# A change to a kernel

A Trainium2 kernel in raw Bass. Each change is traced through the code before it is run; then its result is given, and at the end why.

## The inputs

From the reference program:

~~~python
kernel_name = 'mk_decoder_postln_d2_seqx_r4_4b9cbd'
~~~

The reference program's inputs, by name, type and shape:

~~~text
x: float32 [8, 256, 256]
ctx_768: float32 [8, 77, 192]
L0_attn_Wq: float32 [256, 256]
L0_attn_Wk: float32 [256, 256]
L0_attn_Wv: float32 [256, 512]
L0_attn_Wg: float32 [256, 512]
L0_attn_gk_w1: float32 [256, 16]
L0_attn_gk_w2: float32 [16, 256]
L0_attn_gk_b2: float32 [256]
L0_attn_g_norm_w: float32 [128]
L0_attn_Wo: float32 [512, 256]
L0_xattn_Wq: float32 [256, 256]
L0_xattn_bq: float32 [256]
L0_xattn_Wkv: float32 [512, 192]
L0_xattn_bkv: float32 [512]
L0_xattn_Wo: float32 [256, 256]
L0_xattn_bo: float32 [256]
L0_ffn_Wg: float32 [256, 8]
L0_ffn_W1: float32 [8, 256, 512]
L0_ffn_W2: float32 [8, 256, 512]
L0_ffn_W3: float32 [8, 512, 256]
L1_attn_Wq: float32 [256, 256]
L1_attn_bq: float32 [256]
L1_attn_Wk: float32 [256, 256]
L1_attn_bk: float32 [256]
L1_attn_Wv: float32 [256, 256]
L1_attn_bv: float32 [256]
L1_attn_Wo: float32 [256, 256]
L1_attn_bo: float32 [256]
L1_xattn_Wq: float32 [256, 256]
L1_xattn_bq: float32 [256]
L1_xattn_Wk: float32 [192, 256]
L1_xattn_bk: float32 [256]
L1_xattn_Wv: float32 [192, 256]
L1_xattn_bv: float32 [256]
L1_xattn_Wo: float32 [256, 256]
L1_xattn_bo: float32 [256]
L1_ffn_gate_w: float32 [8, 256]
L1_ffn_w1: float32 [8, 256, 256]
L1_ffn_b1: float32 [8, 256]
L1_ffn_w2: float32 [8, 256, 256]
L1_ffn_b2: float32 [8, 256]
~~~

## The kernel

This version passes the check below. Parts that the changes do not touch are left out, as marked.

~~~python
from contextlib import ExitStack
import numpy as np
import concourse.bass as bass
from concourse import mybir
F32 = mybir.dt.float32
F32R = mybir.dt.float32r
I32 = mybir.dt.int32
BF16 = mybir.dt.bfloat16
ALU = mybir.AluOpType
ACT = mybir.ActivationFunctionType
AX = mybir.AxisListType
P = 128
B, L, D = 8, 256, 256
NT = L // P
KC = D // P
TILES = B * NT
PAIRS = B // 2
M, DC = 77, 192
# ... lines 19 to 24 left out
H, DH = 16, 16
RT = 4
G = H // RT
# ... lines 28 to 30 left out
TILES0 = (2 * TILES * P + E * (P - 1)) // P
CAP = int(1.25 * B * L / E)
ROOM = B * L
PICKS = 2 * B * L
EARLY = TILES - 2 * NT
WBUFS = 3
XBUFS = 4
SURE = -(-(2 * EARLY * P - E * (P - 1)) // P)
TILES1 = E * CAP // P
PAIR1 = 2 * CAP // P
# ... lines 41 to 46 stand in the diff
class Attn:
    def __init__(self, name, before, every, selfattn, clip):
        self.name, self.before, self.every, self.selfattn, self.clip = name, before, every, selfattn, clip
        self.keys = P if selfattn else M
        self.key_tiles = NT if selfattn else 1
        self.nk = self.keys * self.key_tiles
        self.score_units = G if selfattn else NT
        self.exp_units = G if selfattn else KC
    def at(self, n):
        return self.before + self.every * n
    def scores_at(self, n):
        if self is X0:
            return NT * n
        return NT * PAIRS + (G + NT) * n + (0 if self.selfattn else G)
    def exps_at(self, n):
        if self is X0:
            return KC * n
        return KC * PAIRS + (G + KC) * n + (0 if self.selfattn else G)
X0 = Attn("x0", 0, 1, False, False)
S1 = Attn("s1", PAIRS, 2, True, False)
X1 = Attn("x1", PAIRS + 1, 2, False, True)
# ... lines 68 to 76 left out
def cross_stages(c, clip):
    out = [("k", c), ("kz", c), ("v", c), ("va", c), ("turn", c), ("xinT", c), ("q", c), ("qe", c), ("xb", c)]
    for t in range(NT):
        out += [("scores", c, t), ("max", c, t)]
    out += [("split", c), ("nmT", c), ("nmTe", c)]
    for k in range(KC):
        out.append(("ST", c, k))
        if clip:
            out += [("clip", c, k), ("shift", c, k), ("exp", c, k)]
        else:
            out.append(("exp", c, k))
    return out + after_probs(c)
# ... lines 89 to 100 left out
def self_head(c):
    return [(n, c) for n in ("turn", "xinT", "k", "kz", "q", "qe", "v", "va")]
def lockstep(n, stages):
    return [(s, p, n) for s in stages for p in range(2)]
def with_extra(n, stages, extra):
    out = []
    for s in stages:
        out += lockstep(n, [s]) + [(e, 0, n) for e in extra.get(s[0], [])]
    return out
def first_layer():
    out = lockstep(0, [("g_keys",), ("g_low",), ("g_decay",), ("g_z",)])
    for n in range(PAIRS):
        last = n + 1 == PAIRS
        out += with_extra(n, [(s,) for s in ("g_sp", "g_wv", "g_vs", "g_sums", "g_dec", "g_wg", "g_th", "g_scal", "g_gate", "g_gw",
                                             "g_sc", "g_mask", "g_mix", "g_sq", "g_y", "g_rms", "g_nd")],
                          {"g_sp": [("choose",)], "g_mix": [("count",)], "g_y": [("counts",), ("rank",)]} if last else
                          {"g_dec": [("clear",)]} if n == 1 else {})
# ... lines 118 to 125 stand in the diff
        if n + 1 < PAIRS:
            out += lockstep(n + 1, [("g_decay",), ("g_z",)])
        out += lockstep(n, [("o_route",), ("o_logits",), ("store",)])
    return out
def second_layer(n):
# ... lines 131 to 151 stand in the diff
def play(order, stages):
    for (name, *of), p, n in order:
        if name in stages:
            stages[name](p, n, *of)
def build_program(nc, dram, out, early0, sent0, sent1, outs0, outs1):
    with ExitStack() as ctx:
        def sb(name, shape, dt=F32):
            return ctx.enter_context(nc.sbuf_tensor("sb_" + name, shape, dt))
        sems = {}
        def S(name):
            if name not in sems:
                sems[name] = ctx.enter_context(nc.semaphore(name))
            return sems[name]
# ... lines 165 to 167 left out
        headrow = sb("headrow", [P, G, P], BF16)
        identb = sb("identb", [P, P], BF16)
        winmask = sb("winmask", [P, 2, P], BF16)
        tiebreak = sb("tiebreak", [P, TILES, E])
# ... lines 172 to 176 left out
        reset_early = sb("reset_early", [P, E * EARLY])
        reset_late = sb("reset_late", [P, E * (TILES - EARLY)])
        tile_start = sb("tile_start", [P, TILES])
        tile_no = sb("tile_no", [P, TILES0])
        base = sb("base", [P, 2, E])
        limit = sb("limit", [P, E])
# ... lines 183 to 193 stand in the diff
        wts = sb("wts", [P, 2, TILES])
        hot = sb("hot", [P, 2, TILES, E])
        rt = sb("rt", [P, TILES, E])
        masked = sb("masked", [P, TILES, E])
        rank = sb("rank", [P, E * TILES])
        part = sb("part", [P, E * TILES])
        top = sb("top", [P, 8, TILES])
# ... lines 201 to 204 left out
        counts = sb("counts", [P, 2 * E * EARLY])
        keep = sb("keep", [P, 2, TILES])
        slot = sb("slot", [P, 2, TILES])
        place_at = sb("place_at", [P, 2, 2, TILES])
        slot_i = sb("slot_i", [P, 2, TILES], I32)
        owned = sb("owned", [P, TILES0, E])
        table = sb("table", [P, 2, TILES0])
        table_i = sb("table_i", [P, TILES0], I32)
# ... lines 213 to 218 stand in the diff
        WREG = 8192
        wreg = sb("wreg", [P, WREG])
        def view(t, off, dims, rows=P):
            v = t[0:rows, off:off + int(np.prod(dims))]
            if len(dims) == 2:
                v = v.rearrange("p (a b) -> p a b", a=dims[0])
            if len(dims) == 3:
                v = v.rearrange("p (a b c) -> p a b c", a=dims[0], b=dims[1])
            return v
        def place(t, off, end, items):
            got = {}
            for name, dims in items:
                got[name] = view(t, off, dims)
                off += int(np.prod(dims))
            assert off <= end, (off, end)
            return got
        def attn_items(n):
            return [(f"{n}_{w}", (KC, D)) for w in ("wq", "wk")] + [(f"{n}_{w}", (KC, D)) for w in ("wv", "wo")] + \
# ... lines 237 to 243 left out
        COMMON, REGION = 5120, 10752
        arena = sb("arena", [P, 2 * (COMMON + REGION)])
# ... lines 246 to 266 left out
            b["va"] = sb(f"va{p}", [P, NT, H, 2 * DH])
# ... lines 268 to 271 left out
        for k in range(WBUFS):
            w0t.append(type("Weights", (), place(arena, COMMON + 3072 * k, COMMON + REGION, [
                ("all", (3072,)), ])))
            w0t[k].w1, w0t[k].w2, w0t[k].w3 = (view(arena, COMMON + 3072 * k + o, d) for o, d in
                                               ((0, (KC, FH)), (1024, (KC, FH)), (2048, (MC, D))))
        x0t = [sb(f"x0t{k}", [P, D]) for k in range(XBUFS)]
        y0t = [view(arena, 2 * COMMON + REGION + D * k, (D,)) for k in range(XBUFS)]
        for p in range(2):
            o = 2 * COMMON + REGION + D * XBUFS + 1536 * p
            slots0.append(type("Slots", (), place(arena, o, o + 1536, [("xT", (KC, P)), ("sil", (FH,)), ("hT", (MC, P))])))
        x1t, y1t = view(arena, 0, (TILES1, D)), view(arena, TILES1 * D, (TILES1, D))
        xT1 = view(arena, 2 * TILES1 * D, (KC, TILES1 * P))
        o = 3 * TILES1 * D
        for k in range(XBUFS):
            experts1.append(type("Expert", (), place(arena, o, o + 1282, [("w1", (KC, D)), ("w2", (KC, D)), ("b1", (KC,)), ("b2", (D,))])))
            o += 1282
        hid1 = [view(arena, o + KC * CAP * k, (KC, CAP)) for k in range(2)]
# ... lines 289 to 300 stand in the diff
        def halves(ap):
            return ap.rearrange("p (a b) -> p a b", a=2)
        def chunks128(ap):
            return ap.rearrange("p (a b) -> p a b", b=P)
        block = ctx.enter_context(nc.Block())
        def load_weight(eng, n, signal):
            src = dram[n]
            dst = W.get(n, always.get(n))
            if n[-2:] in ("bv", "bo") or n == "a_gn":
                src = src.broadcast_to([P, src.shape[1]])
            if n in ("x0_wk", "x0_wv", "x1_wk", "x1_wv"):
                for k in range(KC):
                    eng.dma_start(dst[0:CC, k, :], src[k * CC:(k + 1) * CC, :]).then_inc(S(signal), 16)
            else:
                eng.dma_start(dst, src).then_inc(S(signal), 16)
# ... lines 316 to 320 left out
        order0 = first_layer()
# ... lines 322 to 328 left out
        def tiles_of(e, gathered):
            first = PAIR1 * (e // 2)
# ... lines 331 to 335 left out
        def parts_of(e):
            out, at = [], 0
            while at < CAP:
                row = CAP * e + at
# ... lines 340 to 349 left out
        def _(sp):
# ... lines 351 to 364 left out
            def send(p, n, layer):
                tile = 4 * n + 2 * p
                sp.wait_ge(S("store"), B * layer + 2 * n + p + 1)
                late = layer or n + 1 == PAIRS
                for rows in (sent1,) if layer else (sent0,) if late else (early0, sent0):
                    to = rows[2 * P * tile:2 * P * (tile + NT), :].rearrange("(t k p) d -> p t k d", p=P, k=2)
# ... lines 371 to 373 left out
            for n in range(1, PAIRS):
                for p in range(2):
                    sp.wait_ge(S(f"h_kv{p}"), 2 * X0.at(n))
# ... lines 377 to 380 left out
            def load_weights(j):
                sp.wait_ge(S("table"), 2 if j >= SURE else 1)
# ... lines 383 to 385 left out
            sp.wait_ge(S("h_res0"), X0.at(PAIRS))
            sp.wait_ge(S("placed"), 1)
# ... lines 388 to 398 left out
            def fetch(p, n):
                first = 2 * L * (2 * n + p)
                sp.dma_start(bufs[p].yg, outs0[first:first + 2 * L, :].rearrange("(t k p) d -> p t k d", p=P, k=2)
                             ).then_inc(S(f"fetched{p}"), 16)
            for k in range(XBUFS):
                sp.wait_ge(S(f"t_out{k}"), 16 * len(range(k, TILES0, XBUFS)))
# ... lines 405 to 408 left out
            for n in range(1, PAIRS):
                for p in range(2):
                    sp.wait_ge(S(f"a_res{p}"), PAIRS + n)
                    fetch(p, n)
                for p in range(2):
                    sp.wait_ge(S(f"h_kv{p}"), 2 * (X1.at(n - 1) + 1))
# ... lines 415 to 419 left out
            for p in range(2):
                sp.wait_ge(S(f"logits{p}"), 2 * PAIRS)
# ... lines 422 to 433 left out
            sp.wait_ge(S("e_out"), 16 * TILES1)
# ... lines 435 to 443 left out
        def _(act):
# ... lines 445 to 467 left out
            def exp(p, n, c, u):
                b = bufs[p]
                act.wait_ge(S(f"h_ST{p}"), c.exps_at(n) + u + 1)
                if c.selfattn:
                    src, dst = bank(p, 0, RT).rearrange("p r k -> p (r k)"), b.PT[:, u, :]
                else:
                    src = bank(p, 0, RT)[0:M].rearrange("p r (g q) -> p g r q", g=2)
                    dst = b.PT[0:M, 2 * u:2 * u + 2, 0:RT * L].rearrange("p g (r q) -> p g r q", r=RT)
                nc.scalar.activation(dst, src, ACT.Exp).then_inc(S(f"h_PT{p}"), 1)
# ... lines 477 to 479 left out
            def onT(p, n, c):
                act.wait_ge(S(f"h_onT_done{p}"), c.at(n) + 1)
                nc.scalar.activation(bufs[p].onT, halves(bank(p, 2)), ACT.Copy).then_inc(S(f"h_onT{p}"), 1)
# ... lines 483 to 530 left out
            stages = {"xinT": xinT, "qe": queries, "nmTe": shifts, "exp": exp, "OT": heads, "onT": onT, "o_T": out_T, "o_logits": out_logits,
# ... lines 532 to 538 left out
            def picks(nth, placed):
                act.wait_ge(S("placed"), placed)
                nc.scalar.activation(raw[:, :], ps[:, 0, 0:P], ACT.Copy).then_inc(S("raw"), 1)
# ... lines 542 to 552 left out
            def outputs0(j):
                act.wait_ge(S("t_y"), j + 1)
                if j >= XBUFS:
                    act.wait_ge(S(f"t_out{j % XBUFS}"), 16 * (j // XBUFS))
                nc.scalar.activation(y0t[j % XBUFS], bank(1, 3)[:, 0:D], ACT.Copy).then_inc(S("t_ys"), 1)
# ... lines 558 to 572 left out
            for e in range(E):
                b = experts1[e % XBUFS]
                act.wait_ge(S(f"t_w{e % XBUFS}"), weights_at(e))
                if e > 1:
                    act.wait_ge(S("e_y"), e - 1)
                for m in range(KC):
                    act.wait_ge(S("e_u"), KC * e + m + 1)
                    nc.scalar.activation(hid1[e % 2][:, m, :], ps[:, 2 + m, 0:CAP], ACT.Silu, bias=b.b1[:, m:m + 1]).then_inc(S("e_h"), 1)
# ... lines 581 to 588 left out
        def _(dve):
# ... lines 590 to 600 left out
            def scale_bias(names, signal):
                for k, n in enumerate(names):
                    ins = v.tensor_scalar(W[n], W[n], QSCALE, None, ALU.mult)
                ins.then_inc(S(signal), 1)
# ... lines 605 to 607 left out
            v.tensor_scalar(W["a_gn"], W["a_gn"], 0.5, None, ALU.mult).then_inc(S("rescaled"), 1)
            def layernorm(n, p, k, src):
# ... lines 610 to 612 left out
                v.bn_stats(b.st1, src[:, 1, :]).then_inc(S(f"{n}_moments{p}"), 1)
# ... lines 614 to 618 left out
                v.tensor_scalar(b.var, b.mv[:, :, 1], EPS, None, ALU.add).then_inc(S(f"{n}_moments{p}"), 1)
# ... lines 620 to 626 left out
            def keys(p, n, c):
                b = bufs[p]
                dve.wait_ge(S(f"h_kv{p}"), 2 * c.at(n) + 1)
                kz = keys_of(c, p)
# ... lines 631 to 654 left out
            def split(p, n, c):
# ... lines 656 to 662 left out
                v.tensor_copy(b.nmb[:, :, 0:G], nm).then_inc(S(f"h_nm{p}"), 1)
                dve.wait_ge(S(f"h_nm{p}"), c.at(n) + 1)
                v.tensor_tensor(b.nmb[:, :, G:2 * G], nm, b.nmb[:, :, 0:G], ALU.subtract).then_inc(S(f"h_nmb{p}"), 1)
# ... lines 666 to 669 left out
            def norm(p, n, c):
# ... lines 671 to 675 left out
                v.tensor_tensor(b.on.rearrange("p t (h x) -> p t h x", h=H), o[:, :, :, 0:DH],
                                b.rec.unsqueeze(3).broadcast_to([P, NT, H, DH]), ALU.mult).then_inc(S(f"h_on{p}"), 1)
            def residual(p, n, c):
# ... lines 679 to 681 left out
                v.tensor_tensor(b.res, halves(bank(p, 3)), b.xb, ALU.add).then_inc(S(f"h_res{p}"), 1)
                layernorm("h", p, c.at(n), b.res)
            def final(p, n, c):
                normalise("h", p, c.at(n), bufs[p].res, bufs[p].xB if c.selfattn else bufs[p].xo)
            def gla_gate(p, n):
                b = bufs[p]
                dve.wait_ge(S(f"gla_act{p}"), GLA_ACT.done("th", n))
                v.scalar_tensor_tensor(out=b.gw, in0=b.th, scalar=1.0, in1=bank(p, 2, 2), op0=ALU.add,
                                       op1=ALU.mult).then_inc(S(f"gla_dve{p}"), 1)
# ... lines 691 to 696 left out
            def sums(p, n):
# ... lines 698 to 705 left out
                dve.wait_ge(S(f"gla_dve{p}"), GLA_DVE.done("G", n))
# ... lines 707 to 711 left out
            def scaled(p, n):
# ... lines 713 to 715 left out
                v.scalar_tensor_tensor(out=b.qd, in0=halves(bank(p, 0)), scalar=GDK ** -0.5, in1=b.Eq,
                                       op0=ALU.mult, op1=ALU.mult).then_inc(S(f"gla_dve{p}"), 1)
# ... lines 718 to 722 left out
            def mask(p, n):
                b = bufs[p]
                dve.wait_ge(S(f"gla_pe{p}"), GLA_PE.done("A", n))
                v.tensor_tensor(b.AT.rearrange("p (h a) s -> p h (a s)", h=GH), bank(p, 0, 4)[:, :, 0:3 * P],
                                causal[:, :, :].rearrange("p a s -> p (a s)").unsqueeze(1).broadcast_to([P, GH, 3 * P]),
                                ALU.mult).then_inc(S(f"gla_dve{p}"), 1)
            def gated(p, n):
                b = bufs[p]
                dve.wait_ge(S(f"gla_act{p}"), GLA_ACT.done("sq", n))
                v.tensor_reduce(b.ms, b.sq.rearrange("p t (h d) -> p (t h) d", h=GH), axis=AX.X, op=ALU.add).then_inc(S(f"gla_dve{p}"), 1)
                dve.wait_ge(S(f"gla_dve{p}"), GLA_DVE.done("ms", n))
                v.tensor_scalar(b.ms, b.ms, EPS, None, ALU.add).then_inc(S(f"gla_dve{p}"), 1)
                dve.wait_ge(S(f"gla_pool{p}"), GLA_POOL.done("gatew", n))
                v.tensor_tensor(b.y, bank(p, 0, 2), b.gw, ALU.mult).then_inc(S(f"gla_dve{p}"), 1)
            def gla_residual(p, n):
                b = bufs[p]
                dve.wait_ge(S(f"gla_pe{p}"), GLA_PE.done("wo", n))
                v.tensor_tensor(b.res, halves(bank(p, 3)), b.xtok, ALU.add).then_inc(S(f"a_res{p}"), 1)
# ... lines 741 to 758 left out
            stages = {"kz": keys, "va": values, "max": maxima, "split": split, "clip": clip, "norm": norm, "res": residual, "final": final,
# ... lines 760 to 762 left out
            def link(ins):
                chain[0] += 1
                ins.then_inc(S("router_chain"), 1)
                dve.wait_ge(S("router_chain"), chain[0])
# ... lines 767 to 770 left out
            def choose(first, last):
# ... lines 772 to 774 left out
                src = logits[:, t, :]
                for k in range(2):
# ... lines 777 to 782 left out
                    if k == 0:
                        link(v.scalar_tensor_tensor(out=masked[:, t, :], in0=hot[:, 0, t], scalar=-BIG, in1=logits[:, t, :],
                                                    op0=ALU.mult, op1=ALU.add))
                        src = masked[:, t, :]
                v.tensor_tensor(masked[:, t, :], hot[:, 0, t], hot[:, 1, t], ALU.add).then_inc(S("chosen"), 1)
            def ranks(first, last, nth, before, total):
# ... lines 789 to 809 left out
                v.tensor_tensor(place_at[:, 0, :, t], slot[:, :, t], place_at[:, 1, :, t], ALU.subtract).then_inc(S("ranked"), 1)
                dve.wait_ge(S("ranked"), nth)
# ... lines 812 to 817 left out
            def owners(first, last, cum, nth, skipped):
                n = last - first
                mine, row, own, no = table[:, 0, 0:n], table[:, 1, 0:n], owned[:, 0:n, :], tile_no[:, 0:n]
# ... lines 821 to 824 left out
                v.tensor_scalar(table_i[:, first:last], mine, float(E - 1), None, ALU.min).then_inc(S("table"), 1)
                dve.wait_ge(S("table"), nth)
# ... lines 827 to 829 left out
                if skipped is not None:
                    link(v.tensor_scalar(row, row, skipped, None, ALU.add))
                link(v.tensor_scalar(perm[:, first:last], row, row_no[:, 0:1], None, ALU.is_equal))
            def table_early():
                link(v.scalar_tensor_tensor(out=cnt[:, 0, :], in0=start[:, 1, :], scalar=float(1 - P), in1=base[:, 0, :],
                                            op0=ALU.add, op1=ALU.subtract))
                tiles_full(cnt[:, 0, :])
                link(v.tensor_tensor_scan(cnt[:, 2, :], ones[:, 0:E], cnt[:, 1, :], 0.0, ALU.mult, ALU.add))
                link(v.tensor_scalar(sure[:, 1:E + 1], cnt[:, 2, :], float(SURE), None, ALU.min))
                link(v.tensor_tensor(whole[:, 0:E], sure[:, 1:E + 1], sure[:, 0:E], ALU.subtract))
                link(v.tensor_tensor(cnt[:, 3, :], stride[:, :], whole[:, 0:E], ALU.subtract))
                owners(0, SURE, sure[:, 1:E + 1], 1, None)
            def table_late():
                tokens(0)
                tiles_full(cnt[:, 0, :])
                link(v.tensor_tensor(cnt[:, 1, :], cnt[:, 1, :], whole[:, 0:E], ALU.subtract))
                link(v.tensor_tensor_scan(cnt[:, 2, :], ones[:, 0:E], cnt[:, 1, :], 0.0, ALU.mult, ALU.add))
                link(v.tensor_tensor(cnt[:, 3, :], whole[:, 1:E + 1], whole[:, 0:E], ALU.subtract))
                link(v.tensor_tensor(cnt[:, 3, :], cnt[:, 3, :], cnt[:, 1, :], ALU.subtract))
                link(v.tensor_tensor(cnt[:, 3, :], cnt[:, 3, :], stride[:, :], ALU.add))
# ... lines 850 to 865 stand in the diff
                                ).then_inc(S("top2"), 1)
                dve.wait_ge(S("exp2"), nth)
                if over_all:
                    link(v.tensor_reduce(top[:, 6, :], rt[:, :, :], axis=AX.X, op=ALU.add))
                else:
                    link(v.tensor_scalar(top[:, 6, :], top[:, 5, :], 1.0, None, ALU.add))
                link(v.reciprocal(wts[:, 0, :], top[:, 6, :]))
                link(v.tensor_tensor(wts[:, 1, :], top[:, 5, :], wts[:, 0, :], ALU.mult))
            def drop():
                pt = view(part, 0, (E, TILES))
                link(v.tensor_scalar(cnt[:, 1, :], cnt[:, 0, :], float(CAP), None, ALU.is_le))
                for k in range(2):
                    link(v.tensor_tensor(pt, by_expert(hot[:, k]), over(cnt[:, 1, :], TILES), ALU.mult))
                    link(v.tensor_reduce(keep[:, k, :], pt.rearrange("p e t -> p t e"), axis=AX.X, op=ALU.add))
                link(v.tensor_tensor(wts[:, :, :], wts[:, :, :], keep[:, :, :], ALU.mult))
            def choose_early(p, n, layer):
                for q in range(2):
                    dve.wait_ge(S(f"logits{q}"), (layer + 1) * PAIRS - 1)
                choose(0, EARLY)
            def counts_early(p, n, layer):
                dve.wait_ge(S("counted"), 2 * layer + 1)
                v.tensor_copy(counts[:, :], bank(0, 1 if layer else 3)[:, 0:2 * E * EARLY]).then_inc(S("counts"), 1)
            def rank_early(p, n, layer):
                dve.wait_ge(S("counts"), layer + 1)
                ranks(0, EARLY, 2 * layer + 1, counts[:, 0:E * EARLY], counts[:, E * EARLY:2 * E * EARLY])
            def choose_late(layer):
                for q in range(2):
                    dve.wait_ge(S(f"logits{q}"), (layer + 1) * PAIRS)
                choose(EARLY, TILES)
            def rank_late(layer):
                dve.wait_ge(S("counted"), 2 * layer + 2)
                n = E * (TILES - EARLY)
# ... lines 898 to 904 stand in the diff
                b, p = slots0[j % 2], j % 2
                dve.wait_ge(S("t_X"), j + 1)
                v.tensor_copy(b.xT, bank(0, 3)[:, 0:D].rearrange("p (k t) -> p k t", k=KC)).then_inc(S("t_xT"), 1)
            def hidden0(j):
                b, p = slots0[j % 2], j % 2
# ... lines 910 to 913 left out
                v.tensor_tensor(b.hT.rearrange("p m t -> p (m t)"), bank(p, 2), b.sil, ALU.mult).then_inc(S("t_h"), 1)
            turned0(0)
            for j in range(TILES0):
                if j + 1 < TILES0:
                    turned0(j + 1)
                hidden0(j)
                if j == LATE_CHOOSE:
                    choose_late(0)
# ... lines 922 to 928 stand in the diff
                    index(idx0[:, SURE:TILES0], ps[:, 4, :], TILES0 - SURE, 2)
                if j == LATE_WEIGHTS:
                    weigh(1, False)
            dve.wait_ge(S("c_weights"), c_loads)
            scale_bias(["s1_bq", "x1_bq"], "rescaled")
            play(head1, stages)
            for order in order1:
# ... lines 936 to 942 stand in the diff
            drop()
            def turned1(e):
                dve.wait_ge(S("e_X"), e + 1)
                tiles = tiles_of(e, True)
                v.tensor_copy(xT1[:, :, P * tiles[0]:P * (tiles[-1] + 1)], ps[:, 0:2, 0:P * len(tiles)]).then_inc(S("e_xT"), 1)
            def outputs1(e):
                dve.wait_ge(S("e_y"), e + 1)
                for tile, row, n, _ in parts_of(e):
                    r = slice(row, row + n)
                    ins = v.tensor_tensor(y1t[r, tile, :], y1_at(e, tile, r),
                                          experts1[e % XBUFS].b2[r, :], ALU.add)
# ... lines 954 to 959 left out
            def mix_second(b):
# ... lines 961 to 975 left out
                v.tensor_scalar(ln[:, :, 8], ln[:, :, 7], EPS, None, ALU.add).then_inc(S("vars"), 1)
# ... lines 977 to 987 left out
        def _(pool):
# ... lines 989 to 993 left out
            def rstd(n, p, k):
                b = bufs[p]
                pool.wait_ge(S(f"{n}_moments{p}"), 3 * (k + 1))
                g.tensor_tensor(b.rstd, b.var, neghalf[:, 0:NT], ALU.pow).then_inc(S(f"{n}_rstd{p}"), 1)
            def attn_rstd(p, n, c):
                rstd("h", p, c.at(n))
            def biased(p, n, c):
                b = bufs[p]
                if c is X1:
                    pool.wait_ge(S(f"h_out{p}"), S1.at(n) + 1)
                else:
                    pool.wait_ge(S(f"a_out{p}"), n + 1 + (PAIRS if c is S1 else 0))
                g.tensor_tensor(b.xb, b.xB if c is X1 else b.xA, W[f"{c.name}_bo"].unsqueeze(1).broadcast_to([P, NT, D]),
                                ALU.add).then_inc(S(f"h_xb{p}"), 1)
            def store(p, n, c):
# ... lines 1009 to 1022 stand in the diff
                    pool.wait_ge(S("cleared"), 16 * 3)
                    pool.wait_ge(S("sent_early"), 16 * 4 * (PAIRS - 1))
                if j == SURE:
                    pool.wait_ge(S("indexed"), 2)
                    pool.wait_ge(S("sent0"), 16 * 2 * B)
                if j >= XBUFS:
                    pool.wait_ge(S("t_X"), j - XBUFS + 1)
                g.indirect_dma_start(x0t[j % XBUFS][:, :], None, (sent0 if j >= SURE else early0)[:, :], bass.IndirectOffsetOnAxis(ap=idx0[:, j:j + 1], axis=0)
                                     ).then_inc(S(f"t_in{j % XBUFS}"), 16)
            def gather_first(p, n):
                for j in range(XBUFS):
                    gather0(j)
            def gla_gate(p, n):
# ... lines 1036 to 1038 left out
                g.tensor_tensor(gw, gw, W["a_gn"].unsqueeze(1).broadcast_to([P, NT * GH, GDV]), ALU.mult).then_inc(S(f"gla_pool{p}"), 1)
            def rms(p, n):
                b = bufs[p]
                pool.wait_ge(S(f"gla_dve{p}"), GLA_DVE.done("mse", n))
                g.tensor_tensor(b.rms, b.ms, neghalf[:, :], ALU.pow).then_inc(S(f"gla_pool{p}"), 1)
                pool.wait_ge(S(f"gla_pool{p}"), GLA_POOL.done("rms", n))
                pool.wait_ge(S(f"gla_dve{p}"), GLA_DVE.done("y", n))
                y = b.y[:, 0, :].rearrange("p (h d) -> p h d", h=GH)
# ... lines 1047 to 1053 stand in the diff
                                     ).then_inc(S(f"t_out{j % XBUFS}"), 16)
                if j + XBUFS < TILES0:
                    gather0(j + XBUFS)
# ... lines 1057 to 1063 stand in the diff
                                         ).then_inc(S(f"t_in{e % XBUFS}"), 16)
            pool.wait_ge(S("indexed"), 3)
            pool.wait_ge(S("sent1"), 16 * 2 * B)
            for e in range(XBUFS):
                gather1(e)
            for e in range(E):
# ... lines 1070 to 1073 left out
                if e + XBUFS < E:
                    gather1(e + XBUFS)
# ... lines 1076 to 1080 left out
        def _(pe):
            mm, tr = nc.tensor.matmul, nc.tensor.transpose
            def turn(p, n, c):
                b = bufs[p]
                if c is X1:
                    pe.wait_ge(S(f"h_out{p}"), S1.at(n) + 1)
                else:
                    pe.wait_ge(S(f"a_out{p}"), n + 1 + (PAIRS if c is S1 else 0))
# ... lines 1089 to 1099 left out
            def project_k(p, n, c):
# ... lines 1101 to 1104 left out
                else:
# ... lines 1106 to 1109 left out
                    else:
                        pe.wait_ge(S(f"a_in{p}"), 64 * PAIRS + 32 * (n + 1))
                    ins = feat(bank(p, 0), W[f"{c.name}_wk"], b.ctxT, CC, M)
                ins.then_inc(S(f"h_kv{p}"), 1)
            def project_q(p, n, c):
                pe.wait_ge(S(f"h_xinT{p}"), c.at(n) + 1)
                if c.selfattn:
                    pe.wait_ge(S(f"logits{p}"), PAIRS + n)
                feat(bank(p, 2 if c.selfattn else 3), W[f"{c.name}_wq"], bufs[p].xinT, P, L).then_inc(S(f"h_q{p}"), 1)
            def project_v(p, n, c):
                b = bufs[p]
                if c.selfattn and n:
                    pe.wait_ge(S(f"h_res{p}"), X1.at(n - 1) + 1)
                if c is X1 and n + 1 == PAIRS and p == 0:
                    pe.wait_ge(S("counts"), 2)
# ... lines 1125 to 1133 left out
            def scores(p, n, c, u):
                b, kz = bufs[p], keys_of(c, p)
# ... lines 1136 to 1141 left out
                if c.selfattn:
# ... lines 1143 to 1146 left out
                    for r in range(RT):
                        ins = mm(bank(p, r)[:, P:P + L], identb[:, :], winmask[:, :, :].rearrange("p a k -> p (a k)"), start=False, stop=True,
                                 skip_group_check=True)
# ... lines 1150 to 1167 left out
            def products(p, n, c, u):
                b, kz = bufs[p], keys_of(c, p)
# ... lines 1170 to 1181 left out
                if c.selfattn:
                    shifted(p, c, (u, u), range(RT), False)
                    for r in range(RT):
                        ins = mm(bank(p, r)[:, P:P + L], identb[:, :], winmask[:, :, :].rearrange("p a k -> p (a k)"), start=False, stop=True,
                                 skip_group_check=True)
# ... lines 1187 to 1194 left out
            def values(p, n, c):
                b = bufs[p]
                pe.wait_ge(S(f"h_PT{p}"), c.exps_at(n) + c.exp_units)
                for g in range(G):
                    for kt in range(c.key_tiles):
                        for r in range(RT):
                            first = r * c.key_tiles * L + kt * L
# ... lines 1202 to 1247 left out
            def gla_decay(p, n):
                b = bufs[p]
                pe.wait_ge(S(f"gla_act{p}"), GLA_ACT.done("g1", n))
                if n:
                    pe.wait_ge(S(f"h_res{p}"), X0.at(n))
# ... lines 1253 to 1289 left out
            def gla_turn(p, n):
                b = bufs[p]
                if n + 1 == PAIRS and p == 0:
                    pe.wait_ge(S("counts"), 1)
# ... lines 1294 to 1301 left out
            def gla_out(p, n):
                b = bufs[p]
                pe.wait_ge(S(f"gla_act{p}"), GLA_ACT.done("yT", n))
                for t in range(NT):
                    for k in range(VC):
                        ins = mm(bank(p, 3)[:, t * D:(t + 1) * D], b.yT[:, t, k * P:(k + 1) * P], W["a_wo"][:, k, :],
                                 start=(k == 0), stop=(k == VC - 1))
                ins.then_inc(S(f"gla_pe{p}"), 1)
            stages = {"turn": turn, "k": project_k, "q": project_q, "v": project_v, "scores": scores, "nmT": shift_rows, "ST": products,
                      "shift": shift, "values": values, "untr": untranspose, "tout": turn_out, "wo": project_out,
                      "o_turn": lambda p, n: turn_result(p, n, X0), "o_route": lambda p, n: route(p, n, r0),
                      "g_keys": gla_keys, "g_decay": gla_decay, "g_wv": gla_values, "g_wg": gla_gates, "g_sc": gla_scores,
                      "g_mix": gla_mix, "g_turn": gla_turn, "g_wo": gla_out}
            def count(nth, to, first, last):
                pe.wait_ge(S("chosen"), nth)
                chosen, n = masked[:, first:last, :].rearrange("p t e -> p (t e)"), E * (last - first)
                mm(to[:, 0:n], causal[:, 0, :], chosen, start=True, stop=True)
# ... lines 1319 to 1350 stand in the diff
                pe.wait_ge(S(f"t_in{j % XBUFS}"), 16 * (j // XBUFS + 1))
                if j < 2:
                    pe.wait_ge(S(f"logits{p}"), PAIRS)
                for k in range(KC):
                    ins = tr(bank(0, 3)[:, k * P:(k + 1) * P], x0t[j % XBUFS][:, k * P:(k + 1) * P], ident[:, :])
                ins.then_inc(S("t_X"), 1)
            def hidden0(j, w, to, signal):
                for m in range(MC):
                    for k in range(KC):
                        ins = mm(to[:, m * P:(m + 1) * P], w[:, k, m * P:(m + 1) * P], slots0[j % 2].xT[:, k, :],
                                 start=(k == 0), stop=(k == KC - 1))
                ins.then_inc(S(signal), 1)
# ... lines 1363 to 1371 left out
            for j in range(TILES0):
# ... lines 1373 to 1376 left out
                if j + 1 < TILES0:
# ... lines 1378 to 1383 left out
                if j == LATE_CHOOSE + 1:
                    count(2, bank(1, 0), EARLY, TILES)
                if j == LATE_HOTS + 1:
                    place_late(0)
                if j == LATE_RAW:
                    by_tile(ps[:, 4, :], perm[:, SURE:TILES0], 2)
            outputs0(TILES0 - 1)
            pe.wait_ge(S("c_weights"), c_loads)
            play(head1, stages)
# ... lines 1393 to 1399 stand in the diff
                if e:
                    pe.wait_ge(S("e_xT"), e)
                for k in range(KC):
                    for i, t in enumerate(tiles):
                        ins = tr(ps[:, k, P * i:P * (i + 1)], x1t[:, t, k * P:(k + 1) * P], ident[:, :])
                ins.then_inc(S("e_X"), 1)
            count(4, bank(1, 0), EARLY, TILES)
            place_late(1)
            by_tile(ps[:, 4, :], ident[:, 0:TILES1], 3)
            turn1(0)
            for e in range(E):
                b = experts1[e % XBUFS]
                if e + 1 < E:
                    turn1(e + 1)
                pe.wait_ge(S(f"t_w{e % XBUFS}"), weights_at(e))
# ... lines 1415 to 1430 left out
def kernel(**inputs):
# ... lines 1432 to 1476 left out
    r = np.arange(P)
    upper = (r[None, :] >= r[:, None]).astype(np.float32)
    d["ident"] = np.eye(P, dtype=np.float32)
    d["identb"] = np.eye(P, dtype=bf)
    d["causal"] = np.stack([upper, upper, np.ones((P, P), np.float32)], 1)
    odd = (r // DH % 2).astype(np.float32)
    d["headmask"] = np.stack([1 - odd, odd], 1)
    part = r % (2 * DH)
    d["headrow"] = np.broadcast_to(((part[:, None] % G == np.arange(G)[None]) & (part[:, None] < 2 * G))[:, :, None], (P, G, P)).astype(bf)
    d["winmask"] = np.stack([np.where(r[None, :] > r[:, None], -BIG, 0), np.where(r[None, :] < r[:, None], -BIG, 0)], 1).astype(bf)
    d["tiebreak"] = np.broadcast_to(E - np.arange(E, dtype=np.float32), (P, TILES, E))
    tiles = np.arange(TILES)
    for n, t in (("early", EARLY), ("late", TILES - EARLY)):
        d["reset_" + n] = np.broadcast_to(np.tile(np.arange(t) > 0, E).astype(np.float32), (P, E * t))
    d["tile_start"] = np.broadcast_to((tiles * P).astype(np.float32), (P, TILES))
    d["tile_no"] = np.broadcast_to(np.arange(TILES0, dtype=np.float32), (P, TILES0))
    d["base"] = np.broadcast_to(np.stack([ROOM * np.arange(E, dtype=np.float32), CAP * np.arange(E, dtype=np.float32)]), (P, 2, E))
    d["limit"] = d["base"][:, 1] + np.float32(CAP)
# ... lines 1495 to 1501 stand in the diff
        t = np.ascontiguousarray(t)
        arrays["in_" + n] = t
        dram[n] = nc.dram_tensor("in_" + n, t.shape, mybir.dt.from_np(t.dtype), kind="ExternalInput").ap()
    out = nc.dram_tensor("out_x", (B, NT, P, D), F32, kind="ExternalOutput").ap()
    sent0, sent1, outs0, outs1 = (nc.dram_tensor(n, (PICKS + TILES1 * P, D), F32, kind="Internal").ap() for n in ("sent0", "sent1", "outs0", "outs1"))
    early0 = nc.dram_tensor("early0", (2 * EARLY * P, D), F32, kind="Internal").ap()
# ... lines 1508 to 1510 left out
~~~

## The check

Each version is built for the chip and then run in the instruction-level simulator with its race detector on. The run must end, and the outputs must be finite and agree with the reference within bounds. A version can fail by a data race, a semaphore race, a deadlock, NaN or inf, wrong values, a read of memory that it has not written, or a refusal by the build. The simulator fills memory that was never written with NaN and refuses most reads of bytes that still belong to an earlier tile.

## Change 1, to the kernel above

~~~diff
--- before.py
+++ after.py
@@ -41,6 +41,7 @@
 HOTS = 2 * EARLY
 LATE_CHOOSE, LATE_RANK, LATE_HOTS, LATE_TABLE, LATE_RAW, LATE_INDEX, LATE_WEIGHTS = 0, 2, 3, 5, 7, 7, 8
 FAR = 128 * P
+CODE = (127 + 7) * P
 CLAMP = 10000.0
 EPS = 1e-5
 BIG = 1e30
@@ -118,8 +119,8 @@
         out += [(("k", X0), 0, n)] + lockstep(n, [("g_turn",), ("g_yT",), ("g_wo",)]) + [(("k", X0), 1, n)]
         out += lockstep(n, [("g_res",), ("g_rstd",), ("g_fin",)])
         out += with_extra(n, cross_stages(X0, False)[1:],
-                          {"xb": [("hots",)], "split": [("table",)], "tout": [("place", 0, HOTS // 2)], "wo": [("place", HOTS // 2, HOTS)],
-                           "res": [("raw",), ("turned",)], "final": [("index",), ("gather",)]} if last else {})
+                          {"split": [("hots",), ("table",)], "tout": [("place",)], "onT": [("raw",)], "wo": [("turned",)],
+                           "res": [("index",)], "rstd": [("gather",)]} if last else {})
         if n + 1 < PAIRS:
             out += lockstep(n + 1, [("g_keys",), ("g_low",)])
         out += lockstep(n, [("o_turn",), ("o_T",)])
@@ -131,21 +132,19 @@
     ahead = lockstep(n + 1, [("mix",), ("mix_rstd",), ("mix_fin",)])
     out = []
     last = n + 1 == PAIRS
-    extra = {"tout": [("count",), ("counts",)]} if last else {}
     for s in self_stages(S1, [("between",)]):
         if s == ("between",):
-            out += [(("choose",), 0, n)] if last else ahead
+            out += [(("rank",), 0, n), (("hots",), 0, n)] if last else ahead
         else:
-            out += with_extra(n, [s], extra)
-    out += with_extra(n, cross_stages(X1, True), {"va": [("rank",)], "xb": [("hots",)], "tout": [("place", 0, HOTS // 2)],
-                                                  "wo": [("place", HOTS // 2, HOTS)]} if last else {})
+            out += lockstep(n, [s])
+    out += with_extra(n, cross_stages(X1, True), {"tout": [("place",)]} if last else {})
     if n + 1 < PAIRS:
         out += lockstep(n + 1, self_head(S1)[:2])
         out.append((("k", S1), 0, n + 1))
         out += lockstep(n, [("o_turn",), ("o_T",)])
         out.append((("k", S1), 1, n + 1))
         out += lockstep(n, [("o_route",), ("o_logits",), ("store",)])
-        out += lockstep(n + 1, self_head(S1)[3:])
+        out += with_extra(n + 1, self_head(S1)[3:], {"kz": [("choose",)], "qe": [("count",), ("counts",)]} if n + 2 == PAIRS else {})
     else:
         out += lockstep(n, [("o_turn",), ("o_T",), ("o_route",), ("o_logits",), ("store",)])
     return out
@@ -183,11 +182,12 @@
         stride = sb("stride", [P, E])
         count_up = sb("count_up", [P, 2, P], BF16)
         row_no = sb("row_no", [P, 1])
+        row_up = sb("row_up", [P, 1])
         nobody = sb("nobody", [P, TILES0])
         zeros = sb("zeros", [P, D])
         always = {"ident": ident, "causal": causal, "headmask": headmask, "headrow": headrow, "identb": identb,
                   "winmask": winmask, "tiebreak": tiebreak, "r0": r0, "r1": r1, "reset_early": reset_early, "reset_late": reset_late, "tile_start": tile_start,
-                  "tile_no": tile_no, "base": base, "limit": limit, "stride": stride, "count_up": count_up, "row_no": row_no, "nobody": nobody}
+                  "tile_no": tile_no, "base": base, "limit": limit, "stride": stride, "count_up": count_up, "row_no": row_no, "row_up": row_up, "nobody": nobody}
         always = {n: t[:] for n, t in always.items()}
         xres = sb("xres", [P, TILES, D])
         logits = sb("logits", [P, TILES, E])
@@ -213,6 +213,7 @@
         perm = sb("perm", [P, TILES0])
         raw = sb("raw", [P, P])
         unused = sb("unused", [P, TILES0])
+        code = sb("code", [P, TILES0], I32)
         idx0 = sb("idx0", [P, TILES0], I32)
         idx1 = sb("idx1", [P, TILES1], I32)
         lnrow = sb("lnrow", [P, B, NT, 12])
@@ -289,12 +290,11 @@
         yg_all = view(arena, o + 2 * KC * CAP, (B * NT, 2, D))
         assert o + 2 * KC * CAP + B * NT * 2 * D <= 2 * (COMMON + REGION)
         def hot_places(layer):
-            spare = [(wreg, WREG - 3064, 15), (arena, 0, 5), (arena, COMMON + REGION, 5)] if layer else \
-                    [(arena, p * (COMMON + REGION) + COMMON + 1536 + 2048 * g + 1024, 5) for p in range(2) for g in range(G)]
-            return [view(t, off + 192 * k, (192,)).bitcast(BF16).rearrange("p (a b) -> p a b", a=3) for t, off, n in spare for k in range(n)][:HOTS]
+            spare = [(wreg, WREG - 2048, 16), (arena, 0, 8)] if layer else [(arena, COMMON + 1536 + 2048 * g + 1024, 8) for g in range(G)]
+            return [view(t, off + P * k, (P,)).bitcast(BF16).rearrange("p (a b) -> p a b", a=2) for t, off, n in spare for k in range(n)][:HOTS]
         hots = [hot_places(layer) for layer in range(2)]
-        late_hots = [[view(t, off + 192 * k, (192,)).bitcast(BF16).rearrange("p (a b) -> p a b", a=3) for k in range(2 * (TILES - EARLY))]
-                     for t, off in ((arena, 2 * COMMON + REGION + D * XBUFS + 2 * 1536), (wreg, WREG - 3064))]
+        late_hots = [[view(t, off + P * k, (P,)).bitcast(BF16).rearrange("p (a b) -> p a b", a=2) for k in range(2 * (TILES - EARLY))]
+                     for t, off in ((arena, 2 * COMMON + REGION + D * XBUFS + 2 * 1536), (wreg, WREG - 2048))]
         ps = ctx.enter_context(nc.psum_tensor("ps", [P, 8, 512], F32))
         def bank(p, n, k=1):
             return ps[:, 4 * p + n, :] if k == 1 else ps[:, 4 * p + n:4 * p + n + k, :]
@@ -850,16 +850,18 @@
                 owners(SURE, TILES0, cnt[:, 2, :], 2, whole[:, 0:1])
             def index(to, src, n, nth):
                 dve.wait_ge(S("turned"), nth)
-                link(v.scalar_tensor_tensor(out=unused[:, 0:n], in0=src[:, 0:n], scalar=0.0, in1=nobody[:, 0:n], op0=ALU.is_equal, op1=ALU.mult))
-                v.scalar_tensor_tensor(out=to, in0=src[:, 0:n], scalar=float(-P), in1=unused[:, 0:n], op0=ALU.add, op1=ALU.add
+                link(v.tensor_scalar(code[:, 0:n], src[:, 0:n].bitcast(I32), 16, None, ALU.logical_shift_right))
+                link(v.scalar_tensor_tensor(out=unused[:, 0:n], in0=code[:, 0:n], scalar=0.0, in1=nobody[:, 0:n], op0=ALU.is_equal, op1=ALU.mult))
+                v.scalar_tensor_tensor(out=to, in0=code[:, 0:n], scalar=float(-CODE), in1=unused[:, 0:n], op0=ALU.add, op1=ALU.add
                                        ).then_inc(S("indexed"), 1)
-            def hots_late(layer, signalled):
-                for i, to in enumerate(late_hots[layer]):
-                    k, t = i % 2, EARLY + i // 2
+            def one_hots(tables, first, signal):
+                for i, to in enumerate(tables):
+                    k, t = i % 2, first + i // 2
                     row, col = place_at[:, 0, k, t:t + 1], place_at[:, 1, k, t:t + 1]
-                    v.tensor_scalar(to[:, 0, :], count_up[:, 1, :], row, None, ALU.is_equal)
-                    v.tensor_scalar(to[:, 1, :], count_up[:, 0, :], col, float(P * (2 * t + k + 1)), ALU.is_equal, ALU.mult)
-                    v.tensor_scalar(to[:, 2, :], count_up[:, 0, :], col, row_no[:, 0:1], ALU.is_equal, ALU.mult).then_inc(S("hot_late"), 1)
+                    v.tensor_scalar(to[:, 0, :], count_up[:, 1, :], row, row_up[:, 0:1], ALU.is_equal, ALU.mult)
+                    v.tensor_scalar(to[:, 1, :], count_up[:, 0, :], col, float(2 ** (2 * t + k)), ALU.is_equal, ALU.mult).then_inc(S(signal), 1)
+            def hots_late(layer):
+                one_hots(late_hots[layer], EARLY, "hot_late")
             def weigh(nth, over_all):
                 v.tensor_tensor(top[:, 4, :], top[:, 2, :], top[:, 0, :], ALU.subtract)
                 v.tensor_tensor(rt[:, :, :], logits[:, :, :], top[:, 0, :].unsqueeze(2).broadcast_to([P, TILES, E]), ALU.subtract
@@ -898,7 +900,7 @@
                 ranks(EARLY, TILES, 2 * layer + 2, ps[:, 4, 0:n], ps[:, 4, n:2 * n])
             def routing(layer):
                 return {"choose": lambda p, n: choose_early(p, n, layer), "counts": lambda p, n: counts_early(p, n, layer),
-                        "rank": lambda p, n: rank_early(p, n, layer)}
+                        "rank": lambda p, n: rank_early(p, n, layer), "hots": lambda p, n: one_hots(hots[layer], 0, "hot")}
             play(order0, stages | routing(0) | {"table": lambda p, n: table_early(),
                                                 "index": lambda p, n: index(idx0[:, 0:SURE], ps[:, 1, :], SURE, 1)})
             def turned0(j):
@@ -922,7 +924,7 @@
                 if j == LATE_RANK:
                     rank_late(0)
                 if j == LATE_HOTS:
-                    hots_late(0, 0)
+                    hots_late(0)
                 if j == LATE_TABLE:
                     table_late()
                 if j == LATE_INDEX:
@@ -936,7 +938,7 @@
                 play(order, stages | routing(1))
             choose_late(1)
             rank_late(1)
-            hots_late(1, 1)
+            hots_late(1)
             index(idx1[:, :], ps[:, 4, :], TILES1, 3)
             tokens(1)
             weigh(2, True)
@@ -1009,14 +1011,6 @@
                 tile = 4 * n + 2 * p
                 pool.wait_ge(S(f"h_out{p}"), c.at(n) + 1)
                 g.tensor_copy(xres[:, tile:tile + NT, :], bufs[p].xo).then_inc(S("store"), 1)
-            def hots_early(p, n, layer):
-                pool.wait_ge(S("ranked"), 2 * layer + 1)
-                for i, to in enumerate(hots[layer]):
-                    k, t = i % 2, i // 2
-                    row, col = place_at[:, 0, k, t:t + 1], place_at[:, 1, k, t:t + 1]
-                    g.tensor_scalar(to[:, 0, :], count_up[:, 1, :], row, None, ALU.is_equal)
-                    g.tensor_scalar(to[:, 1, :], count_up[:, 0, :], col, float(P * (2 * t + k + 1)), ALU.is_equal, ALU.mult)
-                    g.tensor_scalar(to[:, 2, :], count_up[:, 0, :], col, row_no[:, 0:1], ALU.is_equal, ALU.mult).then_inc(S("hot"), 1)
             def gather0(j):
                 if j == 0:
                     pool.wait_ge(S("indexed"), 1)
@@ -1047,7 +1041,7 @@
                 g.tensor_tensor(y, y, b.rms[:, 0:GH].unsqueeze(2).broadcast_to([P, GH, GDV]), ALU.mult).then_inc(S(f"gla_pool{p}"), 1)
             stages = {"rstd": attn_rstd, "xb": biased, "store": lambda p, n: store(p, n, X0), "g_gw": gla_gate, "g_rms": rms,
                       "g_rstd": lambda p, n: rstd("a", p, n), "mix_rstd": lambda p, n: rstd("a", p, n + PAIRS)}
-            play(order0, stages | {"hots": lambda p, n: hots_early(p, n, 0), "gather": gather_first})
+            play(order0, stages | {"gather": gather_first})
             for j in range(TILES0):
                 pool.wait_ge(S("t_ys"), j + 1)
                 g.indirect_dma_start(outs0[:, :], bass.IndirectOffsetOnAxis(ap=idx0[:, j:j + 1], axis=0), y0t[j % XBUFS], None
@@ -1057,7 +1051,7 @@
             pool.wait_ge(S("c_weights"), c_loads)
             play(head1, stages)
             for order in order1:
-                play(order, stages | {"store": lambda p, n: store(p, n, X1), "hots": lambda p, n: hots_early(p, n, 1)})
+                play(order, stages | {"store": lambda p, n: store(p, n, X1)})
             def gather1(e):
                 for j in tiles_of(e, True):
                     g.indirect_dma_start(x1t[:, j, :], None, sent1[:, :], bass.IndirectOffsetOnAxis(ap=idx1[:, j:j + 1], axis=0)
@@ -1319,32 +1313,28 @@
                 mm(to[:, n:2 * n], onemat[:, :], chosen, start=True, stop=True).then_inc(S("counted"), 1)
             def count_early(p, n, layer):
                 if layer:
-                    pe.wait_ge(S("h_on0"), 2 * (S1.at(n) + 1))
+                    pe.wait_ge(S("h_xinT0"), S1.at(n) + 1)
                 else:
                     pe.wait_ge(S("gla_dve0"), GLA_DVE.done("AT", n))
                 count(2 * layer + 1, bank(0, 1 if layer else 3), 0, EARLY)
-            def spread(which, built, last):
-                for i, to in which:
-                    pe.wait_ge(S(built[0]), built[1] + i + 1)
-                    for a in range(2):
-                        ins = mm(ps[:, 0, 0:P], to[:, 0, :], to[:, 1 + a, :], start=(built[0] == "hot" and i == 0 and a == 0),
-                                 stop=(last and i == which[-1][0] and a == 1), skip_group_check=True)
+            def spread(tables, signal, before, opens):
+                for i, to in enumerate(tables):
+                    pe.wait_ge(S(signal), before + i + 1)
+                    ins = mm(ps[:, 0, 0:P], to[:, 0, :], to[:, 1, :], start=(opens and i == 0), stop=(i + 1 == len(tables)),
+                             skip_group_check=True)
                 return ins
-            def place_early(p, n, first, last, layer):
-                if first == 0:
-                    pe.wait_ge(S("h_on0"), 2 * ((X1 if layer else X0).at(n) + 1))
-                ins = spread(list(enumerate(hots[layer]))[first:last], ("hot", HOTS * layer), last == HOTS)
-                if last == HOTS:
-                    ins.then_inc(S("placed"), 1)
+            def place_early(p, n, layer):
+                pe.wait_ge(S("h_on0"), 2 * ((X1 if layer else X0).at(n) + 1))
+                spread(hots[layer], "hot", HOTS * layer, True).then_inc(S("placed"), 1)
             def place_late(layer):
-                spread(list(enumerate(late_hots[layer])), ("hot_late", 2 * (TILES - EARLY) * layer), True).then_inc(S("placed"), 1)
+                spread(late_hots[layer], "hot_late", 2 * (TILES - EARLY) * layer, False).then_inc(S("placed"), 1)
             def by_tile(to, tiles, nth):
                 pe.wait_ge(S("raw"), nth)
                 mm(to[:, 0:tiles.shape[1]], raw[:, :], tiles, start=True, stop=True).then_inc(S("turned"), 1)
             def by_tile_early(p, n):
                 by_tile(ps[:, 1, :], perm[:, 0:SURE], 1)
             pe.wait_ge(S("a_first"), first_loads)
-            play(order0, stages | {"count": lambda p, n: count_early(p, n, 0), "place": lambda p, n, i, j: place_early(p, n, i, j, 0),
+            play(order0, stages | {"count": lambda p, n: count_early(p, n, 0), "place": lambda p, n: place_early(p, n, 0),
                                    "turned": by_tile_early})
             def turn0(j):
                 p = j % 2
@@ -1393,7 +1383,7 @@
             for order in order1:
                 play(order, stages | {"o_turn": lambda p, n: turn_result(p, n, X1),
                                       "o_route": lambda p, n: route(p, n + PAIRS, r1), "count": lambda p, n: count_early(p, n, 1),
-                                      "place": lambda p, n, i, j: place_early(p, n, i, j, 1)})
+                                      "place": lambda p, n: place_early(p, n, 1)})
             def turn1(e):
                 tiles = tiles_of(e, True)
                 pe.wait_ge(S(f"t_in{e % XBUFS}"), rows_at(e))
@@ -1495,7 +1485,8 @@
     d["stride"] = np.broadcast_to(np.where(np.arange(E) + 1 < E, ROOM // P, 0).astype(np.float32), (P, E))
     d["count_up"] = np.broadcast_to(np.stack([r, P * r]), (P, 2, P)).astype(bf)
     d["row_no"] = r[:, None].astype(np.float32)
-    d["nobody"] = (PICKS + P + P * (np.arange(TILES0)[None] % TILES1) + r[:, None]).astype(np.float32)
+    d["row_up"] = (P + r[:, None]).astype(np.float32)
+    d["nobody"] = (PICKS + CODE + P * (np.arange(TILES0)[None] % TILES1) + r[:, None]).astype(np.float32)
     nc = bacc.Bacc("TRN2", target_bir_lowering=False, num_devices=1)
     arrays, dram = {}, {}
     for n, t in d.items():
~~~

### Trace

1. Hunks in order.
 - Constants: adds CODE = (127+7)*128 = 17152.
 - `first_layer` extras: hots and table at split, place at tout, raw at onT, turned at wo, index at res, gather at rstd.
 - `second_layer`: choose, count and counts move into the preceding pair's tail (kz, qe); rank and hots go to "between"; place to tout.
 - New SBUF: `row_up` [P,1] and `code` [P,TILES0] I32.
 - `hot_places`/`late_hots`: two 128-wide bf16 rows each (128 floats), at new offsets in `wreg` and `arena`.
 - DVE: `index` gains a shift; `one_hots` replaces Pool's `hots_early` and signals "hot" or "hot_late".
 - Pool: `hots_early` and its wait on "ranked" go.
 - PE: `count_early` waits "h_xinT0"; `spread` does one matmul per table into ps[:,0,0:P].
 - Host: adds `row_up`, changes `nobody`.

2. Encoding. Row 0 holds 128+r at one column, an integer in 128..255, which has 8 significant bits and fits bf16. Row 1 holds 2**(2t+k), at most 2**31. Each hit gives (128+r)*2**(2t+k); the rest add zero. The fp32 bits have exponent field 127+7+2t+k and r in the top 7 mantissa bits, so >>16 gives 17152 + 128*(2t+k) + r. Subtracting CODE gives P*(2t+k)+r, the old result (P*(2t+k+1)+r minus P). Trips: t=0,k=0,r=0 gives 0; t=5,k=1,r=3 gives 1411; t=15,k=1,r=127 gives 4095 = PICKS-1. An empty slot gives 0, then adds `nobody` = PICKS+CODE+..., and CODE cancels. All integers stay below 2^24.

3. `by_tile` multiplies fp32 `raw` by a 0/1 selector, with at most one nonzero term, so the pattern survives. Does the shift act on bits? `src[:, 0:n].bitcast(I32)` is a 4-byte PSUM read and `code` is I32 in SBUF. The Trainium skill's page on DVE scalar operands says logical shifts in raw-bit mode are exact on the 32-bit lane and an immediate is a raw pattern. The code passes an integer 16, not 16.0. How the builder encodes it is not printed; this remains a small risk. Next, `scalar_tensor_tensor` takes int32 `code` with fp32 `nobody`; stream elements convert. Both intermediates go through `link`, so each read follows a completion wait.

4. Size of `code`: `unused` has the same TILES0 width and the same n values (SURE, TILES0-SURE, TILES1). The growth is a few hundred bytes at most. The two pointer scalars `row` and `row_up` are both fp32, as one dtype register requires. The load list for `always` is left out; `row_up` joins it beside `row_no`.

5. `hots` on DVE: are `place_at` values ready? `ranks` ends with the subtract into place_at[:,0] with "ranked", then `dve.wait_ge(S("ranked"), nth)` on the same queue. In layer 0 rank is at g_y and hots at split; in layer 1 they are adjacent. The removed Pool wait is therefore replaced. "hot" rises 24 times per layer, from one engine, and PE waits HOTS*layer+i+1: first 1, middle 13, last 24; layer 1 runs 25..48.

6. Layer 0 storage: COMMON+1536+2048g+1024, eight tables of 128, so 1024 floats to the next 2048 boundary; 24 tables fill g=0..2. `exp` for a cross attention writes `b.PT[0:M, 2*u:2*u+2, 0:RT * L]`, the first 1024 of each group, and values reads from r*L upward within it. Old tables used 960 of the same gap. `w0t` later overlaps this region, but SP first waits `S("placed"), 1`, raised by the last spread matmul. That closes the reuse.

7. Layer 1 storage: wreg from 6144 (old start 5128) to 8192, and arena 0..1023 (old 0..959). The wreg tail grows from 8008 to the 8192 end, and the write is earlier, during S1 instead of X1. Could S1 data still live there? Four matrices of 512, bv and bo of 256, and two 2-wide biases would give 2564 per attention, and twice that is 5128, exactly the old spare start; the item list is partly omitted. At arena 0 the layout is omitted; `yg` has 2*NT*D = 1024 floats and `mix` for the last pair ran in the preceding pair's "between". That fits but is not printed. No printed line contradicts it.

8. `late_hots[1]` overlays the first eight `hots[1]` tables. DVE's `rank_late` waits "counted" 4; `count(4, ...)` is behind `place_early` on PE, and matmuls complete in program order. The overwrite is ordered.

9. Layer 1 choose: logits waits are 2*4-1 = 7, while the order has just emitted o_logits for pair 2 and EARLY = 12 tiles covers pairs 0..2. The passed n+1 is 3, so S1.at(3) = 10 and count waits h_xinT0 >= 11, already emitted. PE count waits "chosen" 3, produced on DVE at kz, whose k stages precede. No cycle.

10. Count writes bank(0,1). Could an earlier result still be there? Count waits h_xinT0 >= 11, so the turn's transposes there have been read, and `project_q` on p=0 waits logits0 >= 7, so the output chain is done too. Which writer follows? S1 scores writes all four banks of p=0. Is DVE's `counts` copy ordered before it? The printed `project_v` wait on counts is for X1 only. The self v projection waits h_res, which reads bank 3, suggesting v lands there; scores must then follow DVE's va evacuation, and va stands after counts on the strict FIFO DVE queue. The scores waits themselves (1136 to 1141) are left out, so this is an inference and not a failure.

11. Layer 0 order: DVE table follows hots at split, and place waits h_on0 from `norm`, later on DVE, so `perm` is written before `by_tile`. ACT raw waits placed; PE turned follows wo and waits raw; DVE index at res waits turned; Pool gather follows rstd and waits indexed. Each wait points to an earlier stage. Index now precedes final on DVE, so the bank 1 read is earlier than o_turn's h_out trigger.

12. `spread`: early opens with start=True on i=0 and late uses start=False, as before, so late tables add to the same 128 columns. Layer 0 and layer 1 both keep that sequence. Zeros and single hits keep the sums exact.

13. Weighing: no certain fault appears. The riskiest new access is the count in bank(0,1) before S1 scores, closed by DVE queue order through va if scores waits on it, since its waits are unseen; next come the earlier arena 0 write and the shift immediate. The encoding is exact and the wait chains are acyclic. The forecast is that the version should pass.

Verdict before the run: it passes the check (chance of passing: 77 in 100).

### Result

The version passed the check. It also gave the right result on a Trainium2 chip.

## Why change 1 passed

A near version produced NaN or inf:

~~~text
NonfiniteError: outs0 has 46080 nan elements, 35.15625%
~~~

From that version to this one:

~~~diff
--- before.py
+++ after.py
@@ -1318,15 +1318,15 @@
                     pe.wait_ge(S("gla_dve0"), GLA_DVE.done("AT", n))
                 count(2 * layer + 1, bank(0, 1 if layer else 3), 0, EARLY)
-            def spread(tables, signal, before, opens, closes):
+            def spread(tables, signal, before, opens):
                 for i, to in enumerate(tables):
                     pe.wait_ge(S(signal), before + i + 1)
-                    ins = mm(ps[:, 0, 0:P], to[:, 0, :], to[:, 1, :], start=(opens and i == 0), stop=(closes and i + 1 == len(tables)),
+                    ins = mm(ps[:, 0, 0:P], to[:, 0, :], to[:, 1, :], start=(opens and i == 0), stop=(i + 1 == len(tables)),
                              skip_group_check=True)
                 return ins
             def place_early(p, n, layer):
                 pe.wait_ge(S("h_on0"), 2 * ((X1 if layer else X0).at(n) + 1))
-                spread(hots[layer], "hot", HOTS * layer, True, not layer).then_inc(S("placed"), 1)
+                spread(hots[layer], "hot", HOTS * layer, True).then_inc(S("placed"), 1)
             def place_late(layer):
-                spread(late_hots[layer], "hot_late", 2 * (TILES - EARLY) * layer, not layer, True).then_inc(S("placed"), 1)
+                spread(late_hots[layer], "hot_late", 2 * (TILES - EARLY) * layer, False).then_inc(S("placed"), 1)
             def by_tile(to, tiles, nth):
                 pe.wait_ge(S("raw"), nth)
~~~

The easiest break was the PSUM sum in `ps[:, 0, 0:P]`. Early tables add up there, `raw` is read once for `idx0[:, 0:SURE]`, and late tables must add to the same sum: the rows from `SURE` on need early picks as well as late ones. The line that keeps this is `start=(opens and i == 0)` with `place_late` passing `False`.

The near version passed `not layer`, so in layer 0 the first late matmul had start set. The Trainium skill's PSUM page decides the case: a matmul with `first_mm` overwrites the elements it writes. This one writes all 128 columns on 128 partitions, so every early code was lost. Early picks placed past `SURE` then read code 0, and `index` turned them into spare `nobody` rows. Their own `outs0` rows were never scattered and stayed NaN.

The message fits: 46080 elements over D = 256 is 180 rows, and 35.15625% is 180 of 512, the 2*L rows of one `fetch`. That this is the read that stopped is likely; the message does not name it. The `stop` edit beside it is harmless on hardware by the same page, where `last_mm` has no observable effect. Layer 1 already passed `False` there.

The trace in hindsight. Step 12 decided it: "late uses start=False, as before, so late tables add to the same 128 columns". It did not say what needs the early sums afterwards: the indices from `SURE` on.

Recounted: 11*128+3 = 1411, 31*128+127 = 4095, 2*2564 = 5128, `S1.at(3)` = 10.

Steps 7 and 10 rested on left-out lines: the weight layout and `arena` offset 0, and where self v lands together with the waits in `scores`. Step 3 left open how the immediate 16 is encoded. The check's pass shows that none of these is a fault as built, the order of the `counts` copy included, though it does not show the left-out lines; the right result on the chip adds support for the shift.

To carry over. When a PSUM sum is read once midway and then extended, check that only its first matmul carries start, and list which later reads still need the earlier terms.
